# Mamba block followed by a six-layer local-attention transformer with output gate

A Trainium2 kernel in raw Bass, and a series of changes to it. Each change is traced through the code, then its result is given.

The kernel runs three phases over eight sequences of 256 tokens: a Mamba phase, a transformer phase of `STEPS` = 48 attention steps, and a gate phase that stores the result. In the transformer phase each engine runs its own unrolled loop over `i`; step `i` attends while step `s = i + 1` is projected, and the feed-forward part works on pairs of steps. PE writes the PSUM banks `R`, `T`, `C0`, `SB` and `OB`; ScalarE and VectorE evacuate them, GpSimd adds up the rotated queries and keys and normalises them, and the sync queue loads weights, rearranges `XT` into `XV` with `arrange_x` and spreads rows of `V` into its window slots with `spread_v`. Buffers such as `V`, `AB` and `PT` have two halves. In these loops the order between engines comes from explicit semaphores whose wait values are computed from the step number.

## The inputs

The reference program's inputs, by name, type and shape:

~~~text
L0_attn_x: float32 [8, 256, 128]
L0_attn_rms_w: float32 [128]
L0_attn_in_W: float32 [128, 512]
L0_attn_in_b: float32 [512]
L0_attn_conv_w: float32 [256, 4]
L0_attn_conv_b: float32 [256]
L0_attn_A_log: float32 [256, 16]
L0_attn_dbc_W: float32 [256, 48]
L0_attn_dbc_b: float32 [48]
L0_attn_dup_W: float32 [16, 256]
L0_attn_dup_b: float32 [256]
L0_attn_out_W: float32 [256, 128]
L0_attn_out_b: float32 [128]
L0_ffn_Wqkv: float32 [6, 128, 3072]
L0_ffn_q_scale: float32 [6, 64]
L0_ffn_k_scale: float32 [6, 64]
L0_ffn_Wo: float32 [6, 1024, 128]
L0_ffn_ln_g: float32 [6, 128]
L0_ffn_ln_b: float32 [6, 128]
L0_ffn_W1: float32 [6, 128, 682]
L0_ffn_b1: float32 [6, 682]
L0_ffn_W2: float32 [6, 341, 128]
L0_ffn_b2: float32 [6, 128]
~~~

## The kernel

This version passes the check below. Parts that the changes do not touch are left out, as marked.

~~~python
from contextlib import ExitStack
import numpy as np
import concourse.bass as bass
from concourse import mybir
ALU = mybir.AluOpType
ACT = mybir.ActivationFunctionType
AX_X = mybir.AxisListType.X
F32 = mybir.dt.float32
BF16 = mybir.dt.bfloat16
F32R = mybir.dt.float32r
P = 128
LN_EXP = "natural_log_exp_and_others"
NB, SEQ, DM = 8, 256, 128
TILES = SEQ // P
DEPTH, HEADS, DH, WIN = 6, 16, 64, 32
INNER = HEADS * DH
GROUPS, GH = 4, 4
FFI = int(DM * 4 * 2 / 3)
FFC = [(0, 128), (128, 128), (256, FFI - 256)]
STEPS = DEPTH * NB
DI, NST, KC, DTR = 256, 16, 4, 16
DBLK = DI // P
NP_ = 4
PIECES = NST // NP_
QK_SCALE = 8.0
MASKED = -1e37
VH = DH + 1
MVEC = 10 + DBLK * (KC + NST)
NVEC = 9
T_USES = ["OT3p", "TR00", "TR01", "TR10", "TR11", "PT0", "TR20", "TR21", "PT1", "OT0", "TR30", "TR31", "PT2", "OT1",
          "PT3", "OT2"]
TPOS = {name: n for n, name in enumerate(T_USES)}
V_IN = 7 * 16
class Memory:
    def __init__(self, nc, ctx):
        self.nc, self.ctx = nc, ctx
    def sb(self, name, shape, dt=F32):
        return self.ctx.enter_context(self.nc.sbuf_tensor(name, shape, dt))
    def sem(self, name):
        return self.ctx.enter_context(self.nc.semaphore(name))
def mamba_phase(nc, t, banks, ident, XT, ST):
    NI = NB * TILES
    with ExitStack() as ctx:
# ... lines 44 to 66 left out
        XN = m.sb("XN", [P, NI, DM])
        HN = m.sb("HN", [P, NI, DM])
        HT = m.sb("HT", [P, NB, SEQ])
# ... lines 70 to 103 left out
        PJ, PC = 8, 7
# ... lines 105 to 110 left out
        SMALL_IN = 16 * len(loads)
        block = ctx.enter_context(nc.Block())
        @block.sync
        def _(sp):
            sp.dma_start(xin[:], t["x"].rearrange("b (i p) n -> p (b i) n", p=P)).then_inc(x_in, 16)
            for dst, src in loads:
                sp.dma_start(dst, src).then_inc(small_in, 16)
        @block.gpsimd
        def _(pool):
            pool.memset(XT[DH:, :, 0:1], 0.0).then_inc(zeroed, 1)
            pool.wait_ge(zeroed, 1)
            pool.memset(XT[0:DH, :, SEQ:], 0.0).then_inc(zeroed, 1)
            pool.wait_ge(zeroed, 2)
            pool.memset(x1p[:, :, 0:KC - 1], 0.0).then_inc(zeroed, 1)
        def pe_x1(pe, b):
            for c in range(DBLK):
                if not isinstance(b, int) or b > 0:
                    pe.wait_ge(proj_copied, (b - 1) * PC + 6 + c)
                pe.matmul(proj[1 - c][:, 0:SEQ], inW[:, c * P:(c + 1) * P], HT[:, b, :], start=True, stop=True)\
                  .then_inc(proj_full, 1)
        def pe_batch(pe, b, first, last):
            def done(n, bk):
                pe.wait_ge(proj_copied, b * PC + n)
                return proj[bk]
# ... lines 135 to 155 left out
            def rows(which, k, bks, full):
                for j in range(NP_):
                    o = bks[j // 2][:, (j % 2) * SEQ:(j % 2 + 1) * SEQ]
                    pick = sel_r[:, which * NST + k * NP_ + j, :]
                    pe.matmul(o, pick, dbc_hi[:], start=True, stop=False, skip_group_check=True)
                    mm = pe.matmul(o, pick, dbc_lo[:], start=False, stop=True, skip_group_check=True)
                mm.then_inc(full, 1)
# ... lines 163 to 185 left out
        def _(pe):
            pe.wait_ge(small_in, SMALL_IN)
            for n in range(8):
# ... lines 189 to 192 left out
                for j in range(4):
                    mm = pe.transpose(proj[n % 2][:, j * P:(j + 1) * P], src[:, 4 * (n % 4) + j, :], ident[:])
                mm.then_inc(tp_full, 1)
            pe.wait_ge(tp_copied, 8)
# ... lines 197 to 201 left out
        def act_x1(act, b, first):
            for c in range(DBLK):
                act.wait_ge(proj_full, c + 1 if first else b * PJ + c)
                if not first:
                    act.wait_ge(conv_done, DBLK * b)
                act.activation(x1p[:, c, KC - 1:], proj[1 - c][:, 0:SEQ], ACT.Identity, bias=inb[:, c:c + 1])\
                   .then_inc(proj_copied, 1)
        def act_conv(act, b):
            for c in range(DBLK):
                act.wait_ge(conv_done, DBLK * b + c + 1)
                act.activation(ce[:, c, :], cv[:, c, :], ACT.Exp, scale=-1.0).then_inc(cexp_done, 1)
# ... lines 213 to 254 left out
        def _(act):
# ... lines 256 to 263 left out
            for n in range(8):
                act.wait_ge(tp_full, n + 1)
                src = proj[n % 2][:].rearrange("p (b t) -> p b t", t=SEQ)
                i = n % 4
                if n < 4:
                    act.activation(XT[0:DH, 2 * i:2 * i + 2, 0:SEQ], src[0:DH], ACT.Copy)
                    act.activation(XT[DH:, 2 * i:2 * i + 2, 1:], src[DH:], ACT.Copy).then_inc(tp_copied, 1)
                else:
                    act.activation(HT[:, 2 * i:2 * i + 2, :], src, ACT.Identity, scale=rmsw).then_inc(tp_copied, 1)
            act_x1(act, 0, True)
            act_conv(act, 0)
# ... lines 275 to 278 left out
        LINKS = (KC - 1) * DBLK + 4 * DBLK + 1 + DBLK + PIECES * DBLK
        def dve_conv(dve, b, first, link):
            for c in range(DBLK):
# ... lines 282 to 286 left out
                for k in range(1, KC):
                    ins = dve.scalar_tensor_tensor(cv[:, c, :], x1p[:, c, k:k + SEQ], cvw[:, c, k:k + 1],
                                                   cv[:, c, :], ALU.mult, ALU.add)
                    if k < KC - 1:
                        link(ins)
                    else:
                        ins.then_inc(conv_done, 1)
        def dve_silu(dve, b, c, src, e, dst, e_done, done, link):
            dve.wait_ge(e_done, DBLK * b + c + 1)
            link(dve.tensor_scalar(den[:, c, :], e[:, c, :], 1.0, None, ALU.add))
            link(dve.reciprocal(den[:, c, :], den[:, c, :]))
            dve.tensor_tensor(dst[:, c, :], src[:, c, :], den[:, c, :], ALU.mult).then_inc(done, 1)
        def dve_batch(dve, b, first, last, before):
            count = [before]
            def link(ins):
                count[0] += 1
                ins.then_inc(dve_link, 1)
                dve.wait_ge(dve_link, b * LINKS + count[0])
# ... lines 305 to 356 left out
            if not last:
                dve_silu(dve, b + 1, 1, cv, ce, x1s, cexp_done, x1_done, link)
            dve.wait_ge(proj_full, b * PJ + (8 if last else 10))
            for h in range(2):
                r = slice(h * DH, (h + 1) * DH)
# ... lines 362 to 368 left out
            def link(ins):
                count[0] += 1
                ins.then_inc(dve_link, 1)
                dve.wait_ge(dve_link, count[0])
            def row(ap):
                return ap.rearrange("p (i o) -> p i o", o=1).broadcast_to([P, NI, DM])
            def rsqrt(k):
                dve.wait_ge(guess_done, 2 * k + 2)
                link(dve.tensor_tensor(newt[:], guess[:], guess[:], ALU.mult))
                link(dve.scalar_tensor_tensor(newt[:], newt[:], -0.5, var[:], ALU.mult, ALU.mult))
                link(dve.scalar_tensor_tensor(rstd[:], newt[:], 1.5, guess[:], ALU.add, ALU.mult))
# ... lines 380 to 412 left out
def transformer_phase(nc, t, R, T, C0, SB, OB, ident, XT):
    with ExitStack() as ctx:
        m = Memory(nc, ctx)
        S = {name: m.sem(name) for name in (
            "qk_full", "v_full", "t_full", "s_full", "o_full", "c_full",
            "sq_done", "v_copied", "t_copied", "ex_done", "sqx_done", "yv_done", "ge_done", "yq_done",
            "mul_done", "ss_done", "ssc_done", "rinv_done", "sb_done", "no_done",
            "ra_done", "xc_done", "xn_done", "gate_done", "rf_done",
            "rs_done", "nm_done", "rt_done", "v_in0", "v_in1", "dve_link", "act_link")}
        identb = m.sb("identb", [P, P], BF16)
        maskb = m.sb("maskb", [P, 2 * TILES * 2 * WIN], BF16)
        rot = m.sb("rot", [P, 2, TILES, 2, DH])
        mean = m.sb("mean", [P, P])
# ... lines 426 to 435 left out
        XV = m.sb("XV", [P, NB, TILES, P])
        AB = m.sb("AB", [P, 2, 8, 512])
# ... lines 438 to 443 left out
        rinv = m.sb("rinv", [P, 64])
        qkT = m.sb("qkT", [P, 2, 4, WIN + SEQ])
        V = m.sb("V", [P, 2, 4, HEADS, VH])
        mx = m.sb("mx", [P, 8])
        Pb = m.sb("Pb", [P, 2, 8, 2 * WIN])
        PT = m.sb("PT", [P, 2, GH, P])
        rden = m.sb("rden", [P, TILES, GH])
        On = m.sb("On", [P, 2, TILES, GH * DH])
        OT = m.sb("OT", [P, 2 * GROUPS, 2, SEQ])
# ... lines 453 to 458 left out
        eps = m.sb("eps", [P, 1])
        xv_in = m.sem("xv_in")
        const_in, wqkv_in = m.sem("const_in"), m.sem("wqkv_in")
        wo_in, w1_in, w2_in = m.sem("wo_in"), m.sem("w1_in"), m.sem("w2_in")
        pool_set, mask_set = m.sem("pool_set"), m.sem("mask_set")
        POOL_SET = 8
        loads = [(yv[:, 0, :], t["c_mask"]), (rot[:], t["c_rot"]),
# ... lines 466 to 468 left out
        CONST_IN = 16 * len(loads)
        def pair_even(i):
            return (i - 2) // 2 if 2 <= i <= STEPS and i % 2 == 0 else None
        def pair_odd(i):
            return (i - 3) // 2 if 3 <= i <= STEPS + 1 and i % 2 == 1 else None
        def xpair(p):
            b = 2 * (p % (NB // 2))
            return XT[:, b:b + 2, 0:SEQ]
        def xhalf(p, h):
            b = 2 * (p % (NB // 2))
            return XT[h * DH:(h + 1) * DH, b:b + 2, h:h + SEQ]
        block = ctx.enter_context(nc.Block())
        @block.sync
        def _(sp):
            def load_qkv(l):
                w = t["Wqkv"][l]
                dst = wqkv[:, l % 2, 0:2 * INNER].rearrange("p (g c n) -> p g c n", g=GROUPS, c=2)
                for c in range(2):
                    sp.dma_start(dst[:, :, c, :], w[:, c * INNER:(c + 1) * INNER]
                                 .rearrange("p (g n) -> p g n", g=GROUPS)).then_inc(wqkv_in, 16)
                sp.dma_start(wqkv[:, l % 2, 2 * INNER:], w[:, 2 * INNER:]).then_inc(wqkv_in, 16)
            def load_wo(l):
                sp.dma_start(wo[:], t["Wo"][l].rearrange("(c p) n -> p c n", p=P)).then_inc(wo_in, 16)
            def load_w1(l):
                sp.dma_start(w1[:], t["W1"][l]).then_inc(w1_in, 16)
            def load_w2(l):
                sp.dma_start(w2[:, 0:2, :], t["W2"][l][0:2 * P, :].rearrange("(c p) n -> p c n", p=P))\
                  .then_inc(w2_in, 16)
                sp.dma_start(w2[0:FFI - 2 * P, 2, :], t["W2"][l][2 * P:FFI, :]).then_inc(w2_in, 16)
            def spread_v(s):
                v_in = S[f"v_in{s % 2}"]
                a = V[:, s % 2]
                sp.wait_ge(S["v_copied"], 4 * s + 2)
                for dst, q, src in ((0, 1, 0), (2, 0, 1), (0, 3, 2), (2, 2, 3)):
                    sp.dma_start(a[q * WIN:(q + 1) * WIN, dst], a[src * WIN:(src + 1) * WIN, 1]).then_inc(v_in, 16)
                sp.wait_ge(S["v_copied"], 4 * s + 4)
                for dst, q, src in ((2, 1, 0), (0, 2, 1), (2, 3, 2)):
                    sp.dma_start(a[q * WIN:(q + 1) * WIN, dst], a[src * WIN:(src + 1) * WIN, 3]).then_inc(v_in, 16)
            def arrange_x(q):
                for h in range(TILES):
                    for b in (2 * q, 2 * q + 1):
                        sp.dma_start(XV[:, b % NB, h, :].rearrange("p (t r) -> p t r", t=TILES),
                                     XT[:, b % NB, 0:SEQ].rearrange("p (t h r) -> p t h r", t=TILES, h=2)[:, :, h, :])\
                          .then_inc(xv_in, 16)
            load_qkv(0)
            for q in range(NB // 2):
                arrange_x(q)
            for dst, src in loads:
                sp.dma_start(dst, src).then_inc(const_in, 16)
            load_wo(0)
            load_w1(0)
            load_w2(0)
            sp.wait_ge(wqkv_in, 48)
            load_qkv(1)
            sp.wait_ge(pool_set, POOL_SET)
            for i in range(-1, STEPS + 2):
                l = i // NB
                p = (i - 4) // 2
                if i >= 4 and i % 2 == 0 and 2 * p + NB < STEPS:
                    sp.wait_ge(S["rf_done"], 2 * p + 2)
                    arrange_x(p + NB // 2)
                if 0 <= i + 1 < STEPS:
                    spread_v(i + 1)
                if i >= NB and i % NB == 1 and l < DEPTH:
                    sp.wait_ge(S["c_full"], 10 * pair_even(i - 1) + 1)
                    sp.wait_ge(wo_in, 16 * l)
                    load_wo(l)
                    sp.wait_ge(wqkv_in, 48 * l + 48)
                    if l + 1 < DEPTH:
                        load_qkv(l + 1)
                if i >= NB and i % NB == 2 and l < DEPTH:
                    sp.wait_ge(S["c_full"], 10 * pair_odd(i - 1) + 10)
                    sp.wait_ge(w1_in, 16 * l)
                    sp.wait_ge(w2_in, 32 * l)
                    load_w1(l)
                    load_w2(l)
        def pe_iter(pe, i):
            s = i + 1
            nxt, att = 0 <= s < STEPS, 0 <= i < STEPS
            pe_, po = pair_even(i), pair_odd(i)
            layer = s // NB
            def qk(u):
                n = 8 * s + u
                if u == 0:
                    pe.wait_ge(wqkv_in, 48 * layer + 48)
                    if layer > 0:
                        pe.wait_ge(S["rf_done"], 2 * ((s - NB) // 2 + 1))
                if u < 2:
                    if s > 0:
                        pe.wait_ge(S["v_copied"], 4 * s - 1 + u)
                else:
                    pe.wait_ge(S["mul_done"], n - 1)
                pe.matmul(R[u % 2][:], XT[:, s % NB, (u % 2) * P:(u % 2 + 1) * P],
                          wqkv[:, layer % 2, (u // 2) * 512:(u // 2 + 1) * 512], start=True, stop=True)\
                  .then_inc(S["qk_full"], 1)
            def v(n):
                if n < 2:
                    pe.wait_ge(S["mul_done"], 8 * s + 7 + n)
                else:
                    pe.wait_ge(S["v_copied"], 4 * s + n - 1)
                hf = n % 2
                if n == 0:
                    pe.wait_ge(xv_in, 64 * (s // 2 + 1))
                pe.matmul(R[n % 2][:], XV[:, s % NB, n // 2, :], wqkv[:, layer % 2, 2 * INNER + hf * 512:2 * INNER + (hf + 1) * 512],
                          start=True, stop=True).then_inc(S["v_full"], 1)
            def t_use(ev):
                n = 16 * i + TPOS[ev]
                if n > 1:
                    pe.wait_ge(S["t_copied"], n - 1)
            def tr(g, tl):
                t_use(f"TR{g}{tl}")
                pe.wait_ge(S["nm_done"], 8 * i + 2 * g + tl + 1)
                for c in range(4):
                    mm = pe.transpose(T[:, c * P:(c + 1) * P], AB[:, i % 2, 2 * g + tl, c * P:(c + 1) * P], ident[:])
                mm.then_inc(S["t_full"], 1)
            def scores(g):
# ... lines 585 to 589 left out
                for c in range(2):
                    for tl in range(TILES):
                        for w in range(4):
                            tok, col = tl * P + w * WIN, (TILES * c + tl) * 2 * WIN
                            for odd in range(2):
                                p0 = DH * odd
                                mm = pe.matmul(SB[w * WIN:(w + 1) * WIN, odd, col:col + 2 * WIN],
                                               qkT[p0:p0 + DH, g % 2, c, WIN + tok:2 * WIN + tok],
                                               qkT[p0:p0 + DH, g % 2, 2 + c, tok:tok + 2 * WIN],
                                               start=False, stop=True, skip_group_check=True)
                mm.then_inc(S["s_full"], 1)
            def ptr(g):
                t_use(f"PT{g}")
                pe.wait_ge(S["ex_done"], 4 * i + g + 1)
                for k in range(GH):
                    mm = pe.transpose(T[:, k * P:(k + 1) * P],
                                      Pb[:, g % 2, 2 * k:2 * k + 2, :].rearrange("p t j -> p (t j)"), ident[:])
                mm.then_inc(S["t_full"], 1)
            def ov(g):
# ... lines 609 to 611 left out
                if g == 0:
                    pe.wait_ge(S[f"v_in{i % 2}"], V_IN * (i // 2 + 1))
                for k in range(GH):
                    hl = 2 * (k % 2) + k // 2
                    for w in range(4):
                        for tl in range(TILES):
                            mm = pe.matmul(OB[w * WIN:(w + 1) * WIN, tl, hl * VH:(hl + 1) * VH],
                                           PT[2 * WIN * tl:2 * WIN * (tl + 1), g % 2, k, w * WIN:(w + 1) * WIN],
                                           V[2 * WIN * tl:2 * WIN * (tl + 1), i % 2, w, GH * g + hl, :],
                                           start=True, stop=True, skip_group_check=True)
                mm.then_inc(S["o_full"], 1)
            def ot(ev):
                step = i - 1 if ev == "OT3p" else i
                g = int(ev[2])
                t_use(ev)
                pe.wait_ge(S["no_done"], 4 * step + g + 1)
                for c in range(2):
                    for tl in range(TILES):
                        mm = pe.transpose(T[:, (2 * c + tl) * P:(2 * c + tl + 1) * P],
                                          On[:, g % 2, tl, c * P:(c + 1) * P], ident[:])
                mm.then_inc(S["t_full"], 1)
            def w_out(g):
                if g == 0:
                    if pe_ > 0:
                        pe.wait_ge(S["rf_done"], 2 * pe_)
                    pe.wait_ge(wo_in, 16 * (2 * pe_ // NB) + 16)
                pe.wait_ge(S["t_copied"], 16 * i if g == 3 else 16 * (i - 1) + TPOS[f"OT{g}"])
                for k in (2 * g, 2 * g + 1):
                    mm = pe.matmul(C0[:], wo[:, k, :], OT[:, k].rearrange("p b t -> p (b t)"), start=k == 0, stop=k == 7)
                if g == 3:
                    mm.then_inc(S["c_full"], 1)
            def mean_x():
                pe.wait_ge(S["ra_done"], 2 * pe_ + 2)
                pe.matmul(C0[:], mean[:], xpair(pe_), start=True, stop=True).then_inc(S["c_full"], 1)
            def var_x():
                pe.wait_ge(S["sqx_done"], pe_ + 1)
                pe.matmul(C0[:], mean[:], sqx[:].rearrange("p b t -> p (b t)"), start=True, stop=True)\
                  .then_inc(S["c_full"], 1)
            def w_1(c, half):
                f0, n = FFC[c]
                if half:
                    if c == 0:
                        pe.wait_ge(S["xn_done"], po + 1)
                        pe.wait_ge(w1_in, 16 * (2 * po // NB) + 16)
                    else:
                        pe.wait_ge(S["ge_done"], 3 * po + c)
                elif c == 0:
                    pe.wait_ge(S["ge_done"], 3 * po + 3)
                else:
                    pe.wait_ge(S["gate_done"], 3 * po + c)
                pe.matmul(C0[0:n, :], w1[:, half * FFI + f0:half * FFI + f0 + n], xc[:].rearrange("p b t -> p (b t)"),
                          start=True, stop=True).then_inc(S["c_full"], 1)
            def w_2():
                pe.wait_ge(S["gate_done"], 3 * po + 3)
                pe.wait_ge(w2_in, 32 * (2 * po // NB) + 32)
                for c, (f0, n) in enumerate(FFC):
                    mm = pe.matmul(C0[:], w2[0:n, c, :], ge[0:n, c, :], start=c == 0, stop=c == 2)
                mm.then_inc(S["c_full"], 1)
            ev, od = pe_ is not None, po is not None
            if 1 <= i <= STEPS:
                ot("OT3p")
            if nxt:
# ... lines 674 to 756 left out
        def act_iter(act, i, links):
            s = i + 1
            nxt, att = 0 <= s < STEPS, 0 <= i < STEPS
            pe_, po = pair_even(i), pair_odd(i)
            ev, od = pe_ is not None, po is not None
            def square_qk(u):
                n = 8 * s + u
                act.wait_ge(S["qk_full"], n + 1)
                if n >= 2:
                    act.wait_ge(S["ss_done"], n - 1)
                act.activation(sq[:, u % 2, :], R[u % 2][:], ACT.Square).then_inc(S["sq_done"], 1)
            def copy_tr(g, tl):
                act.wait_ge(S["t_full"], 16 * i + TPOS[f"TR{g}{tl}"])
                if 4 * i + g >= 2:
                    act.wait_ge(S["s_full"], 4 * i + g - 1)
                act.activation(qkT[:, g % 2, :, WIN + tl * P:WIN + (tl + 1) * P],
                               T.rearrange("p (c t) -> p c t", t=P), ACT.Copy).then_inc(S["t_copied"], 1)
            def exp_p(g):
                act.wait_ge(S["sb_done"], 4 * i + g + 1)
                act.activation(Pb[:, g % 2], Pb[:, g % 2], ACT.Exp, scale=QK_SCALE / 4.0).then_inc(S["ex_done"], 1)
            def copy_pt(g):
                act.wait_ge(S["t_full"], 16 * i + TPOS[f"PT{g}"])
                if 4 * i + g >= 2:
                    act.wait_ge(S["o_full"], 4 * i + g - 1)
                act.activation(PT[:, g % 2], T.rearrange("p (k j) -> p k j", j=P), ACT.Copy).then_inc(S["t_copied"], 1)
            def copy_ot(evn):
                step = i - 1 if evn == "OT3p" else i
                g = int(evn[2])
                act.wait_ge(S["t_full"], 16 * i + TPOS[evn])
                if step >= 2:
                    act.wait_ge(S["c_full"], 10 * (step // 2 - 1) + 1)
                act.activation(OT[:, 2 * g:2 * g + 2, step % 2, :], T.rearrange("p (c t) -> p c t", c=2), ACT.Copy)\
                   .then_inc(S["t_copied"], 1)
            def copy_v(n):
                act.wait_ge(S["v_full"], 4 * s + n + 1)
                if s >= 2:
                    act.wait_ge(S["o_full"], 4 * (s - 1))
                act.activation(V[:, s % 2, 1 + 2 * (n // 2), 8 * (n % 2):8 * (n % 2) + 8, 0:DH],
                               R[n % 2].rearrange("p (h d) -> p h d", h=8), ACT.Copy).then_inc(S["v_copied"], 1)
            def link(ins):
                links[0] += 1
                ins.then_inc(S["act_link"], 1)
                act.wait_ge(S["act_link"], links[0])
            def guess_q():
                act.wait_ge(S["ssc_done"], s + 1)
                link(act.activation(lnq[:], ssc[:], ACT.Ln, scale=2.0 ** 16))
                link(act.activation(yq[:], lnq[:], ACT.Exp, scale=-0.5, bias=ebias[:]))
                act.activation(yq2[:], yq[:], ACT.Square).then_inc(S["yq_done"], 1)
            def square_x():
                act.wait_ge(S["xc_done"], pe_ + 1)
                act.activation(sqx[:], xc[:], ACT.Square).then_inc(S["sqx_done"], 1)
            def guess_v():
                act.wait_ge(S["c_full"], 10 * pe_ + 3)
                link(act.activation(yv[:], C0.rearrange("p (b t) -> p b t", b=2), ACT.Ln, bias=eps[:]))
                link(act.activation(yv[:], yv[:], ACT.Exp, scale=-0.5))
                act.activation(yv2[:], yv[:], ACT.Square).then_inc(S["yv_done"], 1)
            def gelu(c):
                f0, n = FFC[c]
                act.wait_ge(S["c_full"], 10 * po + 4 + c)
                if po > 0:
                    act.wait_ge(S["c_full"], 10 * po)
                act.activation(ge[0:n, c, :], C0[0:n, :], ACT.Gelu, bias=vecs[0:n, 2 * po // NB, 6 + c:7 + c])\
                   .then_inc(S["ge_done"], 1)
            if 1 <= i <= STEPS:
                copy_ot("OT3p")
            if nxt:
                square_qk(0)
            if att:
                copy_tr(0, 0)
            if nxt:
                square_qk(1)
# ... lines 828 to 858 left out
                exp_p(2)
                copy_tr(3, 0)
            if nxt:
                square_qk(6)
            if ev:
                square_x()
            if att:
                copy_tr(3, 1)
                copy_pt(2)
            if nxt:
                square_qk(7)
            if att:
                exp_p(3)
                copy_ot("OT1")
            if nxt:
                copy_v(0)
            if att:
                copy_pt(3)
            if nxt:
                guess_q()
            if ev:
                guess_v()
            if nxt:
                copy_v(1)
            if att:
                copy_ot("OT2")
            if nxt:
                copy_v(2)
                copy_v(3)
        def dve_iter(dve, i, links):
            s = i + 1
            nxt, att = 0 <= s < STEPS, 0 <= i < STEPS
            pe_, po = pair_even(i), pair_odd(i)
            ev, od = pe_ is not None, po is not None
            def unit(u):
                n = 8 * s + u
                if s % NB == 0 and u == 0:
                    dve.wait_ge(S["rt_done"], 2 * TILES * (s // NB + 1))
                dve.wait_ge(S["sq_done"], n + 1)
                if n >= 2:
                    dve.wait_ge(S["rs_done"], n - 1)
                tab = rt[:, (s // NB) % 2]
                dve.tensor_tensor(qc[:, u % 2, :], R[u % 2][:], tab[:, 0, u % 2, :], ALU.mult)
                dve.tensor_tensor(qn[:, u % 2, :].rearrange("p (h z d) -> p h z d", h=8, z=2)[:, :, ::-1, :],
                                  R[u % 2].rearrange("p (h z d) -> p h z d", h=8, z=2),
                                  tab[:, 1, u % 2, :].rearrange("p (h z d) -> p h z d", h=8, z=2), ALU.mult)\
                   .then_inc(S["mul_done"], 1)
                dve.reduce_sum(ssq[:, 8 * u:8 * u + 8], sq[:, u % 2, :].rearrange("p (h d) -> p h d", d=DH), AX_X)\
                   .then_inc(S["ss_done"], 1)
            def guard_q():
                dve.wait_ge(S["ss_done"], 8 * s + 8)
                if s > 0:
                    dve.wait_ge(S["yq_done"], s)
                dve.tensor_scalar(ssc[:], ssq[:], 1e-24, None, ALU.max).then_inc(S["ssc_done"], 1)
            def link(ins):
                links[0] += 1
                ins.then_inc(S["dve_link"], 1)
                dve.wait_ge(S["dve_link"], links[0])
            def norm_q():
                dve.wait_ge(S["yq_done"], s + 1)
                link(dve.tensor_tensor(tq[:], ssc[:], yq2[:], ALU.mult))
                if s > 0:
                    dve.wait_ge(S["nm_done"], 8 * s)
                dve.scalar_tensor_tensor(rinv[:], tq[:], 3.0, yq[:], ALU.subtract, ALU.mult).then_inc(S["rinv_done"], 1)
            def softmax(g):
                dve.wait_ge(S["s_full"], 4 * i + g + 1)
                src = SB[:, :, 0:SEQ].rearrange("p o (h j) -> p o h j", h=4)
                link(dve.reduce_max(mx[:].rearrange("p (o h) -> p o h", o=2), src, AX_X))
                if 4 * i + g >= 2:
                    dve.wait_ge(S["t_full"], 16 * i + TPOS[f"PT{g - 2}"] if g >= 2 else 16 * (i - 1) + TPOS[f"PT{g + 2}"])
                dve.tensor_tensor(Pb[:, g % 2].rearrange("p (o h) j -> p o h j", o=2), src,
                                  mx[:].rearrange("p (o h e) -> p o h e", o=2, e=1).broadcast_to([P, 2, 4, 2 * WIN]),
                                  ALU.subtract).then_inc(S["sb_done"], 1)
            def norm_o(step, g):
                dve.wait_ge(S["o_full"], 4 * step + g + 1)
                o = OB[:, :, 0:GH * VH].rearrange("p t (h d) -> p t h d", h=GH)
                link(dve.reciprocal(rden[:], o[:, :, :, DH]))
                if g >= 2:
                    dve.wait_ge(S["t_full"], 16 * step + TPOS[f"OT{g - 2}"])
                elif step > 0:
                    dve.wait_ge(S["t_full"], 16 * (step - 1) + TPOS["OT2"] if g == 0 else 16 * step + TPOS["OT3p"])
                dve.tensor_tensor(On[:, g % 2].rearrange("p t (h d) -> p t h d", h=GH),
                                  o[:, :, :, 0:DH],
                                  rden[:].rearrange("p t (h e) -> p t h e", e=1).broadcast_to([P, TILES, GH, DH]), ALU.mult)\
                   .then_inc(S["no_done"], 1)
            def res_attention():
                dve.wait_ge(S["c_full"], 10 * pe_ + 1)
                for h in range(2):
                    dve.tensor_tensor(xhalf(pe_, h), C0[h * DH:(h + 1) * DH].rearrange("p (b t) -> p b t", b=2),
                                      xhalf(pe_, h), ALU.add).then_inc(S["ra_done"], 1)
            def center():
                dve.wait_ge(S["c_full"], 10 * pe_ + 2)
                dve.tensor_tensor(xc[:], xpair(pe_), C0.rearrange("p (b t) -> p b t", b=2), ALU.subtract)\
                   .then_inc(S["xc_done"], 1)
            def norm_x():
                dve.wait_ge(S["yv_done"], pe_ + 1)
                link(dve.scalar_tensor_tensor(yv2[:], C0.rearrange("p (b t) -> p b t", b=2), 1e-5, yv2[:],
                                              ALU.add, ALU.mult))
                link(dve.scalar_tensor_tensor(yv[:], yv2[:], 3.0, yv[:], ALU.subtract, ALU.mult))
                link(dve.scalar_tensor_tensor(xc[:], yv[:], -0.5, xc[:], ALU.mult, ALU.mult))
                l = 2 * pe_ // NB
                dve.tensor_scalar(xc[:], xc[:], vecs[:, l, 0:1], vecs[:, l, 1:2], ALU.mult, ALU.add)\
                   .then_inc(S["xn_done"], 1)
            def gate(c):
                f0, n = FFC[c]
                dve.wait_ge(S["c_full"], 10 * po + 7 + c)
                dve.scalar_tensor_tensor(ge[0:n, c, :], C0[0:n, :], vecs[0:n, 2 * po // NB, 3 + c:4 + c], ge[0:n, c, :],
                                         ALU.add, ALU.mult).then_inc(S["gate_done"], 1)
            def res_ff(p):
                dve.wait_ge(S["c_full"], 10 * p + 10)
                for h in range(2):
                    r = slice(h * DH, (h + 1) * DH)
                    dve.scalar_tensor_tensor(xhalf(p, h), C0[r].rearrange("p (b t) -> p b t", b=2),
                                             vecs[r, 2 * p // NB, 2:3], xhalf(p, h), ALU.add, ALU.add)\
                       .then_inc(S["rf_done"], 1)
            if 1 <= i <= STEPS:
                norm_o(i - 1, 3)
            if i >= 4 and i % 2 == 0:
# ... lines 977 to 1016 left out
            if od:
                gate(2)
        def pool_iter(pool, i):
            s = i + 1
            nxt, att = 0 <= s < STEPS, 0 <= i < STEPS
            def tables(l):
                if l >= 2:
                    pool.wait_ge(S["mul_done"], 8 * NB * (l - 1))
                for z in range(2):
                    for tl in range(TILES):
                        pool.tensor_tensor(rt[:, l % 2, z, tl, :].rearrange("p (c h d) -> p c h d", c=2, h=GH),
                                           rot[:, z, tl].rearrange("p c (o d) -> p c o d", o=1)
                                           .broadcast_to([P, 2, GH, DH]),
                                           qks[:, l].rearrange("p c (o d) -> p c o d", o=1)
                                           .broadcast_to([P, 2, GH, DH]), ALU.mult).then_inc(S["rt_done"], 1)
            def normalise(u):
                pool.wait_ge(S["rinv_done"], i + 1)
                pool.wait_ge(S["rs_done"], 8 * i + u + 1)
                o = AB[:, i % 2, u, :].rearrange("p (h d) -> p h d", d=DH)
                r = rinv[:, 8 * u:8 * u + 8].rearrange("p (h o) -> p h o", o=1).broadcast_to([P, 8, DH])
                pool.tensor_tensor(o, o, r, ALU.mult).then_inc(S["nm_done"], 1)
            def rotate_sum(u):
                n = 8 * s + u
                pool.wait_ge(S["mul_done"], n + 1)
                if s >= 2:
                    pool.wait_ge(S["t_full"], 16 * (s - 2) + TPOS[f"TR{u // 2}{u % 2}"])
                pool.tensor_tensor(AB[:, s % 2, u, :], qc[:, u % 2, :], qn[:, u % 2, :], ALU.add)\
                    .then_inc(S["rs_done"], 1)
            if i == -1:
                tables(0)
            if att:
                for u in range(3):
                    normalise(u)
            if nxt:
                rotate_sum(0)
            for u in range(3, 8):
                if att:
                    normalise(u)
                if nxt:
                    rotate_sum(u - 2)
            if i >= 0 and i % NB == 2 and i // NB + 1 < DEPTH:
                tables(i // NB + 1)
            if nxt:
                rotate_sum(6)
                rotate_sum(7)
        @block.gpsimd
        def _(pool):
            pool.memset(mean[:], 1.0 / DM).then_inc(pool_set, 1)
            pool.memset(ebias[:], 8.0 * float(np.log(2.0))).then_inc(pool_set, 1)
            pool.memset(eps[:], 1e-5).then_inc(pool_set, 1)
            for g in range(2):
                pool.memset(qkT[:, g, :, 0:WIN], 0.0).then_inc(pool_set, 1)
                pool.memset(V[:, g, :, :, DH:], 1.0).then_inc(pool_set, 1)
            pool.wait_ge(pool_set, POOL_SET - 1)
            pool.memset(V[0:WIN, :, 0, :, 0:DH], 0.0).then_inc(pool_set, 1)
            pool.wait_ge(pool_set, POOL_SET)
            pool.wait_ge(const_in, CONST_IN)
            for i in range(-1, STEPS + 2):
                pool_iter(pool, i)
        @block.tensor
        def _(pe):
            pe.wait_ge(const_in, CONST_IN)
            pe.wait_ge(pool_set, POOL_SET)
            pe.wait_ge(mask_set, 2)
            for i in range(-1, STEPS + 2):
                pe_iter(pe, i)
        @block.scalar
        def _(act):
            links = [0]
            act.preload_act_table_set(LN_EXP)
            act.wait_ge(const_in, CONST_IN)
            act.wait_ge(pool_set, POOL_SET)
            for i in range(-1, STEPS + 2):
                act_iter(act, i, links)
        @block.vector
        def _(dve):
            links = [0]
            dve.wait_ge(const_in, CONST_IN)
            dve.tensor_copy(maskb[:], yv[:, 0, :]).then_inc(mask_set, 1)
            dve.tensor_copy(identb[:], ident[:]).then_inc(mask_set, 1)
            for i in range(-1, STEPS + 3):
                dve_iter(dve, i, links)
def gate_phase(nc, t, banks, ident, XT, ST):
    with ExitStack() as ctx:
        m = Memory(nc, ctx)
        CH = NB // 2
# ... lines 1103 to 1112 left out
        def _(act):
            for c in range(CH):
                if c >= 2:
                    act.wait_ge(link_s, 3 * (c - 2) + 1)
                act.activation(e[:, c % 2], XT[:, 2 * c:2 * c + 2, :], ACT.Exp, scale=-1.0).then_inc(e_done, 1)
        @block.vector
        def _(dve):
            def link(ins, n):
                ins.then_inc(link_s, 1)
                dve.wait_ge(link_s, n)
# ... lines 1123 to 1141 left out
        def _(pe):
            for c in range(CH):
                pe.wait_ge(p_done, c + 1)
                if c >= 2:
                    pe.wait_ge(o_done, c - 1)
                for j in range(4):
                    mm = pe.transpose(banks[c % 2][:, j * P:(j + 1) * P],
                                      pr[:, c % 2, j // 2, (j % 2) * P:(j % 2 + 1) * P], ident[:])
                mm.then_inc(t_full, 1)
        @block.sync
        def _(sp):
            dst = t["out"].rearrange("b (i p) n -> p (b i) n", p=P)
            src = t["x"].rearrange("b (i p) n -> p (b i) n", p=P)
            for h in range(2):
                sp.dma_start(xin[:, 8 * h:8 * h + 8, :], src[:, 8 * h:8 * h + 8, :]).then_inc(x_in, 16)
            for c in range(CH):
                sp.wait_ge(o_done, c + 1)
                if c >= 1:
                    sp.wait_ge(stored, 16 * c)
                sp.dma_start(dst[:, 4 * c:4 * c + 4, :], out[:, c % 2]).then_inc(stored, 16)
            sp.wait_ge(stored, 16 * CH)
def kernel_body(nc, t):
    with ExitStack() as ctx:
        m = Memory(nc, ctx)
        ident = m.sb("ident", [P, P])
        XT = m.sb("XT", [P, NB, SEQ + 1])
        ST = m.sb("ST", [P, NB, SEQ])
        single = [ctx.enter_context(nc.psum_tensor(f"bank{i}", [P, 512], F32)) for i in range(4)]
        scores = ctx.enter_context(nc.psum_tensor("bank45", [P, 2, 512], F32))
        values = ctx.enter_context(nc.psum_tensor("bank67", [P, 2, 512], F32))
# ... lines 1172 to 1176 left out
def constants():
    f = np.float32
    n = SEQ
    half = np.arange(0, DH, 2, dtype=f)
    inv_freq = (f(1.0) / np.power(f(10000.0), half / f(DH))).astype(f)
    tok = np.arange(n, dtype=f)
    fr = (tok[:, None] * inv_freq[None, :]).astype(f)
    fr = np.concatenate([fr, fr], -1)
    base_scale = (half + f(0.4 * DH)) / f(1.4 * DH)
    power = (tok - f(n // 2)) / f(WIN // 2)
    scale = np.power(base_scale[None, :], power[:, None]).astype(f)
    scale = np.concatenate([scale, scale], -1)
# ... lines 1189 to 1191 left out
    for c, sc in enumerate((scale, (f(1.0) / scale).astype(f))):
        for z, tr in enumerate((cos, sin)):
            tab[:, z, :, c, :] = (tr * sc).astype(f).reshape(TILES, P, DH).transpose(1, 0, 2)
    mask = np.zeros((P, GH // 2, TILES, 2 * WIN), f)
    i, j = np.arange(P)[:, None] % WIN, np.arange(2 * WIN)[None, :]
    bad = (j < i) | (j > i + WIN)
    mask[:] = np.where(bad, f(MASKED), f(0))[:, None, None, :]
    mask[0:WIN, :, 0, 0:WIN] = MASKED
    K = DTR + 2 * NST
    sel = np.zeros((K, 2 * NST, P), f)
# ... lines 1202 to 1204 left out
_INS = {"x": "L0_attn_x", "rms_w": "L0_attn_rms_w", "in_W": "L0_attn_in_W", "in_b": "L0_attn_in_b",
# ... lines 1206 to 1210 left out
def mamba_vectors(g):
    def cols(a):
        return a.reshape(-1, P, *a.shape[1:]).swapaxes(0, 1).reshape(P, -1)
    return np.concatenate([cols(g[n]) for n in ("in_b", "conv_b", "dup_b", "out_b", "rms_w", "conv_w", "A_log")], 1)
def layer_vectors(g):
    v = np.zeros((P, DEPTH, NVEC), np.float32)
    for k, name in enumerate(("ln_g", "ln_b", "b2")):
        v[:, :, k] = g[name].T
    for c, (f0, n) in enumerate(FFC):
        for h in range(2):
            v[:n, :, 3 + 3 * h + c] = g["b1"][:, h * FFI + f0:h * FFI + f0 + n].T
    return v
PACKED = ("in_b", "conv_b", "dup_b", "out_b", "rms_w", "conv_w", "A_log", "ln_g", "ln_b", "b2", "b1")
def kernel(**inputs):
# ... lines 1225 to 1232 left out
    for short, a in {**laid, **constants()}.items():
        a = np.ascontiguousarray(a)
        arrays[f"in_{short}"] = a
        t[short] = nc.dram_tensor(f"in_{short}", a.shape, mybir.dt.from_np(a.dtype), kind="ExternalInput").ap()
    t["out"] = nc.dram_tensor("out_0", given["x"].shape, F32, kind="ExternalOutput").ap()
# ... lines 1238 to 1241 left out
~~~

## The check

Each version is built for the chip and then run in the instruction-level simulator with its race detector on. The run must end, and the outputs must be finite and agree with the reference within bounds. A version can fail by a data race (a PSUM bank conflict among them), a semaphore race, a deadlock, NaN or inf, wrong values, a read of memory that it has not written, or a refusal by the build. The simulator fills memory that was never written with NaN and refuses most reads of bytes that still belong to an earlier tile.

## Change 1, to the kernel above

~~~diff
--- before.py
+++ after.py
@@ -1067,9 +1067,7 @@
             for g in range(2):
                 pool.memset(qkT[:, g, :, 0:WIN], 0.0).then_inc(pool_set, 1)
                 pool.memset(V[:, g, :, :, DH:], 1.0).then_inc(pool_set, 1)
-            pool.wait_ge(pool_set, POOL_SET - 1)
             pool.memset(V[0:WIN, :, 0, :, 0:DH], 0.0).then_inc(pool_set, 1)
-            pool.wait_ge(pool_set, POOL_SET)
             pool.wait_ge(const_in, CONST_IN)
             for i in range(-1, STEPS + 2):
                 pool_iter(pool, i)
~~~

The change removes the two waits on `pool_set` around the last start-up memset of `V` in the GpSimd block, leaving the memsets and their increments. Two things are to be checked: whether the memset of `V[0:WIN, :, 0, :, 0:DH]` shares no bytes with the memsets before it, and whether every reader or later writer of the memset buffers is still ordered after all of them.

`V` has shape `[P, 2, 4, HEADS, VH]` with `VH` = 65. The memsets of `V[:, g, :, :, DH:]` write column 64 only; the last memset writes columns 0 to 63 of slot 0 on partitions 0 to 31. The other five fill `mean`, `ebias`, `eps` and `qkT`, so no byte is written twice. All eight start at partition 0. The Trainium skill's page on the GPSIMD engine gives core k partitions 16k to 16k+15 of every instruction, so partitions 0 to 31 belong to cores 0 and 1 each time and no two cores meet.

Each memset raises `pool_set` by 1, and 3 + 4 + 1 = 8 = `POOL_SET`. PE reads `mean`, `qkT` and `V`; ScalarE reads `ebias` and `eps` and later writes `qkT` and `V`; `spread_v` on the sync queue copies within `V`. Each of the three streams holds `wait_ge(pool_set, POOL_SET)` before its loop, a count that needs all eight completions in any order. The GpSimd loop over `pool_iter` works on `rt`, `AB` and their inputs, which are other tensors.

Verdict: it passes the check.

Result: the version passed the check.

## Change 2, to the kernel above

~~~diff
--- before.py
+++ after.py
@@ -495,15 +495,6 @@
                 sp.dma_start(w2[:, 0:2, :], t["W2"][l][0:2 * P, :].rearrange("(c p) n -> p c n", p=P))\
                   .then_inc(w2_in, 16)
                 sp.dma_start(w2[0:FFI - 2 * P, 2, :], t["W2"][l][2 * P:FFI, :]).then_inc(w2_in, 16)
-            def spread_v(s):
-                v_in = S[f"v_in{s % 2}"]
-                a = V[:, s % 2]
-                sp.wait_ge(S["v_copied"], 4 * s + 2)
-                for dst, q, src in ((0, 1, 0), (2, 0, 1), (0, 3, 2), (2, 2, 3)):
-                    sp.dma_start(a[q * WIN:(q + 1) * WIN, dst], a[src * WIN:(src + 1) * WIN, 1]).then_inc(v_in, 16)
-                sp.wait_ge(S["v_copied"], 4 * s + 4)
-                for dst, q, src in ((2, 1, 0), (0, 2, 1), (2, 3, 2)):
-                    sp.dma_start(a[q * WIN:(q + 1) * WIN, dst], a[src * WIN:(src + 1) * WIN, 3]).then_inc(v_in, 16)
             def arrange_x(q):
                 for h in range(TILES):
                     for b in (2 * q, 2 * q + 1):
@@ -527,8 +518,6 @@
                 if i >= 4 and i % 2 == 0 and 2 * p + NB < STEPS:
                     sp.wait_ge(S["rf_done"], 2 * p + 2)
                     arrange_x(p + NB // 2)
-                if 0 <= i + 1 < STEPS:
-                    spread_v(i + 1)
                 if i >= NB and i % NB == 1 and l < DEPTH:
                     sp.wait_ge(S["c_full"], 10 * pair_even(i - 1) + 1)
                     sp.wait_ge(wo_in, 16 * l)
@@ -797,6 +786,14 @@
                 links[0] += 1
                 ins.then_inc(S["act_link"], 1)
                 act.wait_ge(S["act_link"], links[0])
+            def spread_v(half):
+                v_in = S[f"v_in{s % 2}"]
+                a = V[:, s % 2]
+                act.wait_ge(S["v_copied"], 4 * s + 2 * half + 2)
+                moves = ((2, 1, 0), (0, 2, 1), (2, 3, 2)) if half else ((0, 1, 0), (2, 0, 1), (0, 3, 2), (2, 2, 3))
+                for dst, q, src in moves:
+                    act.dma_start(a[q * WIN:(q + 1) * WIN, dst], a[src * WIN:(src + 1) * WIN, 1 + 2 * half])\
+                       .then_inc(v_in, 16)
             def guess_q():
                 act.wait_ge(S["ssc_done"], s + 1)
                 link(act.activation(lnq[:], ssc[:], ACT.Ln, scale=2.0 ** 16))
@@ -883,8 +880,10 @@
             if att:
                 copy_ot("OT2")
             if nxt:
+                spread_v(0)
                 copy_v(2)
                 copy_v(3)
+                spread_v(1)
         def dve_iter(dve, i, links):
             s = i + 1
             nxt, att = 0 <= s < STEPS, 0 <= i < STEPS
~~~

The change moves the seven `spread_v` copies of each step from the sync queue to the ScalarE queue, in two halves placed among the `copy_v` calls. Two things are to be checked: whether each `spread_v` half is issued only after the `copy_v` writes it reads have completed, and whether all `xv_in` increments of one `arrange_x` are ordered before those of the next one issued inside the loop.

`copy_v(0)` and `copy_v(1)` write slot 1 and bring `v_copied` to 4s + 2. `spread_v(0)` waits for that count and reads slot 1. `spread_v(1)` waits for 4s + 4 and reads slot 3, which `copy_v(2)` and `copy_v(3)` write. Both halves follow the rows they copy.

One `arrange_x` issues four copies, adding 64 to `xv_in`. The calls before the loop reach 256, the call at i = 4 makes 320, and the call at i = 6 makes 384. Between these two the sync stream now waits only for `rf_done` 4. That comes from `res_ff(1)`, hence from `w_2` in PE iteration 5, where `v(0)` asks `xv_in` for 256. Nothing makes the first call land before the second is issued.

At s = 8, `v(0)` waits for 64 * (8 // 2 + 1) = 320. The Trainium skill's DMA page says that early engines of a later DMA sharing the semaphore can fill the count for a slower one. The wait may pass on the second call's increments while part of `XV` is stale: a semaphore race.

Verdict: it fails with a semaphore race.

Result: the version failed with a semaphore race.

~~~text
SemaphoreRace: PE (I-7415) waits for semaphore $163 xv_in >= 320, which can be met by SP (I-1633) (incremented it to 272), SP (I-1634) (incremented it to 288), SP (I-1635) (incremented it to 304), SP (I-1636) (incremented it to 320) and also by SP (I-1638) (incremented it to 336), SP (I-1639) (incremented it to 352), SP (I-1640) (incremented it to 368), SP (I-1641) (incremented it to 384): on hardware the wait may pass after either.
~~~

## Change 3, to the kernel above

~~~diff
--- before.py
+++ after.py
@@ -495,15 +495,6 @@
                 sp.dma_start(w2[:, 0:2, :], t["W2"][l][0:2 * P, :].rearrange("(c p) n -> p c n", p=P))\
                   .then_inc(w2_in, 16)
                 sp.dma_start(w2[0:FFI - 2 * P, 2, :], t["W2"][l][2 * P:FFI, :]).then_inc(w2_in, 16)
-            def spread_v(s):
-                v_in = S[f"v_in{s % 2}"]
-                a = V[:, s % 2]
-                sp.wait_ge(S["v_copied"], 4 * s + 2)
-                for dst, q, src in ((0, 1, 0), (2, 0, 1), (0, 3, 2), (2, 2, 3)):
-                    sp.dma_start(a[q * WIN:(q + 1) * WIN, dst], a[src * WIN:(src + 1) * WIN, 1]).then_inc(v_in, 16)
-                sp.wait_ge(S["v_copied"], 4 * s + 4)
-                for dst, q, src in ((2, 1, 0), (0, 2, 1), (2, 3, 2)):
-                    sp.dma_start(a[q * WIN:(q + 1) * WIN, dst], a[src * WIN:(src + 1) * WIN, 3]).then_inc(v_in, 16)
             def arrange_x(q):
                 for h in range(TILES):
                     for b in (2 * q, 2 * q + 1):
@@ -526,9 +517,8 @@
                 p = (i - 4) // 2
                 if i >= 4 and i % 2 == 0 and 2 * p + NB < STEPS:
                     sp.wait_ge(S["rf_done"], 2 * p + 2)
+                    sp.wait_ge(xv_in, 64 * (p + NB // 2))
                     arrange_x(p + NB // 2)
-                if 0 <= i + 1 < STEPS:
-                    spread_v(i + 1)
                 if i >= NB and i % NB == 1 and l < DEPTH:
                     sp.wait_ge(S["c_full"], 10 * pair_even(i - 1) + 1)
                     sp.wait_ge(wo_in, 16 * l)
@@ -797,6 +787,14 @@
                 links[0] += 1
                 ins.then_inc(S["act_link"], 1)
                 act.wait_ge(S["act_link"], links[0])
+            def spread_v(half):
+                v_in = S[f"v_in{s % 2}"]
+                a = V[:, s % 2]
+                act.wait_ge(S["v_copied"], 4 * s + 2 * half + 2)
+                moves = ((2, 1, 0), (0, 2, 1), (2, 3, 2)) if half else ((0, 1, 0), (2, 0, 1), (0, 3, 2), (2, 2, 3))
+                for dst, q, src in moves:
+                    act.dma_start(a[q * WIN:(q + 1) * WIN, dst], a[src * WIN:(src + 1) * WIN, 1 + 2 * half])\
+                       .then_inc(v_in, 16)
             def guess_q():
                 act.wait_ge(S["ssc_done"], s + 1)
                 link(act.activation(lnq[:], ssc[:], ACT.Ln, scale=2.0 ** 16))
@@ -883,8 +881,10 @@
             if att:
                 copy_ot("OT2")
             if nxt:
+                spread_v(0)
                 copy_v(2)
                 copy_v(3)
+                spread_v(1)
         def dve_iter(dve, i, links):
             s = i + 1
             nxt, att = 0 <= s < STEPS, 0 <= i < STEPS
~~~

The change moves the `spread_v` copies from the sync queue to the ScalarE queue in two halves, and adds a wait on `xv_in` before `arrange_x` in the sync loop. Two things are to be checked: whether `64 * (p + NB // 2)` equals the total of all `xv_in` increments issued before that point, and whether the `v_copied` wait in each `spread_v` half covers the rows it copies.

`arrange_x` issues 2 * 2 copies of 16, so 64 on `xv_in` per call. Four calls stand before the loop and give 256. At i = 2p + 4 the loop has made p further calls, so 256 + 64p = `64 * (p + NB // 2)` is every increment issued so far. The wait passes only when all of them have landed. The call at p = 1 is thus issued after `xv_in` has reached 320, and the wait for 320 in `v(0)` at s = 8 can be met by the call at p = 0 alone. The awaited copies are already issued, so the wait ends.

`copy_v(n)` writes slot `1 + 2 * (n // 2)` and brings `v_copied` to 4s + n + 1. `spread_v(0)` waits for 4s + 2 and reads slot 1; `spread_v(1)` waits for 4s + 4 and reads slot 3. Each stands behind those copies on ScalarE. Seven copies add 7 * 16 = `V_IN`, as `ov` expects. `copy_v` has waited for `o_full` 4(s - 1), so step s - 2 no longer reads that half of `V`.

Verdict: it passes the check.

Result: the version passed the check.

## Change 4, on top of change 3

This one passes the check and is taken as given; later changes start from it.

~~~diff
--- before.py
+++ after.py
@@ -495,6 +495,15 @@
                 sp.dma_start(w2[:, 0:2, :], t["W2"][l][0:2 * P, :].rearrange("(c p) n -> p c n", p=P))\
                   .then_inc(w2_in, 16)
                 sp.dma_start(w2[0:FFI - 2 * P, 2, :], t["W2"][l][2 * P:FFI, :]).then_inc(w2_in, 16)
+            def spread_v(s):
+                v_in = S[f"v_in{s % 2}"]
+                a = V[:, s % 2]
+                sp.wait_ge(S["v_copied"], 4 * s + 2)
+                for dst, q, src in ((0, 1, 0), (2, 0, 1), (0, 3, 2), (2, 2, 3)):
+                    sp.dma_start(a[q * WIN:(q + 1) * WIN, dst], a[src * WIN:(src + 1) * WIN, 1]).then_inc(v_in, 16)
+                sp.wait_ge(S["v_copied"], 4 * s + 4)
+                for dst, q, src in ((2, 1, 0), (0, 2, 1), (2, 3, 2)):
+                    sp.dma_start(a[q * WIN:(q + 1) * WIN, dst], a[src * WIN:(src + 1) * WIN, 3]).then_inc(v_in, 16)
             def arrange_x(q):
                 for h in range(TILES):
                     for b in (2 * q, 2 * q + 1):
~~~

## Change 5, on top of change 4

~~~diff
--- before.py
+++ after.py
@@ -526,8 +526,9 @@
                 p = (i - 4) // 2
                 if i >= 4 and i % 2 == 0 and 2 * p + NB < STEPS:
                     sp.wait_ge(S["rf_done"], 2 * p + 2)
-                    sp.wait_ge(xv_in, 64 * (p + NB // 2))
                     arrange_x(p + NB // 2)
+                if 0 <= i + 1 < STEPS:
+                    spread_v(i + 1)
                 if i >= NB and i % NB == 1 and l < DEPTH:
                     sp.wait_ge(S["c_full"], 10 * pair_even(i - 1) + 1)
                     sp.wait_ge(wo_in, 16 * l)
@@ -890,10 +891,8 @@
             if att:
                 copy_ot("OT2")
             if nxt:
-                spread_v(0)
                 copy_v(2)
                 copy_v(3)
-                spread_v(1)
         def dve_iter(dve, i, links):
             s = i + 1
             nxt, att = 0 <= s < STEPS, 0 <= i < STEPS
~~~

The change issues the `spread_v` copies from the sync loop instead of `act_iter`, and removes the wait on `xv_in` before `arrange_x`. Two things are to be checked: whether the waits left on the sync queue order each `arrange_x`'s `xv_in` increments after those of the previous one, and whether each step's seven copies into `V` are issued exactly once, after the `copy_v` writes they read.

Sync issues `arrange_x(4)` at i = 4, `spread_v(5)` behind it, and at i = 5 waits for `v_copied` 26 before `arrange_x(5)` at i = 6. `copy_v(0)` for s = 6 stands in `act_iter` behind `copy_ot("OT1")` of step 5. That needs `no_done` 22, hence `o_full` 22, hence `ov(0)` of step 5 past `v_in1` = 3 * 112, which counts all of `spread_v(5)`.

By the Trainium skill's DMA page, copies of 128 and of 32 partitions both use 16 engines, each ring is consumed in order, and an increment lands after that engine's earlier writes. So `arrange_x(4)`'s 64 increments are in before `arrange_x(5)` is issued, and `v(0)`'s wait for 320 has one source. `spread_v(i + 1)` follows `arrange_x` at every such i, so the chain repeats.

The sync call covers steps 0 to 47 once, and the diff deletes both calls in `act_iter`. Seven copies give 112 = `V_IN`. The waits for 4s + 2 and 4s + 4 precede the reads of slots 1 and 3, the counts that `copy_v(1)` and `copy_v(3)` complete.

Verdict: it passes the check.

Result: the version passed the check.
